# A change to a kernel

A Trainium2 kernel in raw Bass. Each change is traced through the code before it is run; then its result is given, and at the end why.

## The inputs

From the reference program:

~~~python
kernel_name = 'mk_decoder_postln_d1_seqx_r4_4fc5f6'
~~~

The reference program's inputs, by name, type and shape:

~~~text
x: float32 [2, 512, 1024]
ctx_4096: float32 [2, 1024, 1024]
L0_attn_wq: float32 [4096, 1024]
L0_attn_wk: float32 [1024, 1024]
L0_attn_wv: float32 [1024, 1024]
L0_attn_wo: float32 [1024, 4096]
L0_xattn_x1_scale: float32 [1]
L0_xattn_x1_zp: float32 [1]
L0_xattn_x2_scale: float32 [1]
L0_xattn_x2_zp: float32 [1]
L0_ffn_w_gate: float32 [2752, 1024]
L0_ffn_w_up: float32 [2752, 1024]
L0_ffn_w_down: float32 [1024, 2752]
~~~

## The kernel

This version passes the check below. Parts that the changes do not touch are left out, as marked.

~~~python
from contextlib import ExitStack
import concourse.bass as bass
from concourse import mybir
F32 = mybir.dt.float32
F32R = mybir.dt.float32r
BF16 = mybir.dt.bfloat16
U32 = mybir.dt.uint32
U8 = mybir.dt.uint8
I32 = mybir.dt.int32
ALU = mybir.AluOpType
ACT = mybir.ActivationFunctionType
AX_X = mybir.AxisListType.X
P = 128
BATCH, SEQ, DM = 2, 512, 1024
TOK = BATCH * SEQ
TILES = TOK // P
TPB = SEQ // P
DC = DM // P
HQ, HKV, HD = 32, 8, 128
GROUP = HQ // HKV
UNITS = GROUP * BATCH
# ... lines 22 to 41 left out
QUADS = (HQ + 2 * HKV) // 2
KH = DC // 2
# ... lines 44 to 52 left out
FIRST_SLOT = 5
G1, G2, G3, G4, G5, G6, G7 = range(7)
G_FIRST, G_LAST = 2, FC - 2
def wait(engine, semaphore, count):
    if not isinstance(count, int) or count > 0:
        engine.wait_ge(semaphore, count)
def build(nc, x_rows, x_cols, w_att, ctx_rows, x1_scale, x1_zp, x2_scale, x2_zp, w_gu, w_down, out):
    with ExitStack() as stack:
        def sem(name):
            return stack.enter_context(nc.semaphore(name))
# ... lines 63 to 73 left out
        ident_bf = place("ident_bf", [P, P], BF16)
# ... lines 75 to 150 left out
        x_q = place("x_q", [P, 2, DM], BF16, at_t + 8192)
        x2_whole = place("x2_whole", [P, DC, P], F32, at_t + 20480)
        ctx_sum = place("ctx_sum", [P, BATCH, DM], F32, at_r4 + 32768)
        x_qt = place("x_qt", [P, 2, DC, P], BF16, at_r4 + 40960)
        at_x = xo_at[PA11]
        xt_h = place("xt_h", [P, DC, TOK], F32R, at_x)
        xt_l = place("xt_l", [P, DC, TOK], F32R, at_x + 32768)
# ... lines 158 to 168 left out
        xb_h = place("xb_h", [P, DC, SEQ], F32R, fast(48))
        xb_l = place("xb_l", [P, DC, SEQ], F32R, fast(64))
# ... lines 171 to 175 left out
        xb_raw = place("xb_raw", [P, DC, SEQ], F32, fast(144 - 8))
# ... lines 177 to 205 left out
        def bank(i):
            return ps[:, i, :]
# ... lines 208 to 255 left out
        exp_done = sem("exp_done")
        inverted = sem("inverted")
        p_normed = sem("p_normed")
        pt_done = sem("pt_done")
        p_high = sem("p_high")
        p_low = sem("p_low")
        p_masked = sem("p_masked")
        pv_done = sem("pv_done")
        o_high = sem("o_high")
        o_low = sem("o_low")
        wo_done = sem("wo_done")
        y_added = sem("y_added")
        ctx_loaded = [sem("ctx_loaded0"), sem("ctx_loaded1")]
        ctx_scaled = sem("ctx_scaled")
        ctx_rounded = sem("ctx_rounded")
        ctx_quant = sem("ctx_quant")
        sum_done = sem("sum_done")
        sum_ready = sem("sum_ready")
        ln_step = [sem(f"ln_step{k}") for k in range(3)]
        ln_var = [sem(f"ln_var{k}") for k in range(3)]
        ln_root = [sem(f"ln_root{k}") for k in range(3)]
        ln_scale = [sem(f"ln_scale{k}") for k in range(3)]
        ln_done = [sem(f"ln_done{k}") for k in range(3)]
# ... lines 279 to 286 stand in the diff
        x1_moved = sem("x1_moved")
        cross_done = sem("cross_done")
        cross_added = sem("cross_added")
        x2_turned = sem("x2_turned")
        x2_copied = sem("x2_copied")
        x2_low = sem("x2_low")
        sizes_ready = sem("sizes_ready")
        sample_loaded = sem("sample_loaded")
        size_step = sem("size_step")
        fr_loaded = [sem("fr_loaded0"), sem("fr_loaded1")]
        fu_made = sem("fu_made")
        fu_checked = sem("fu_checked")
        fu_added = sem("fu_added")
        fu_kept = [sem("fu_kept0"), sem("fu_kept1")]
        misfit_found = sem("misfit_found")
        misfit_row = sem("misfit_row")
        misfit_sum = sem("misfit_sum")
        path_chosen = sem("path_chosen")
        stored = sem("stored")
        one_path = [sem(f"one_path{k}") for k in range(38)]
        of_fast = iter(one_path)
        x2_kept = next(of_fast)
        x2_back = [next(of_fast), next(of_fast)]
# ... lines 310 to 363 left out
        k_rows = nc.dram_tensor("k_rows", (HKV, BATCH, P, SEQ), F32).ap()
        v_rows = nc.dram_tensor("v_rows", (HKV, BATCH, P, SEQ), F32).ap()
        q_rows = nc.dram_tensor("q_rows", (HKV, GROUP, BATCH, P, SEQ), F32).ap()
        wo_high = nc.dram_tensor("wo_high", (HKV + 1, GROUP, P, DM), F32).ap()
        wo_low = nc.dram_tensor("wo_low", (HKV + 1, GROUP, P, DM), F32).ap()
# ... lines 369 to 372 left out
        def contexts(g, j, first, last):
            if not first and not last and j in (1, 3):
                return [(g * 2 + (j // 2 - 2), j // 2, g)]
            if last and 1 <= j <= 4:
                k = 2 * (HKV - 2) + j - 1
# ... lines 378 to 449 left out
        OUT_BLOCKS = HKV * 2 * TILES
        TILE_ADDED = [OUT_BLOCKS - 13, OUT_BLOCKS - 12] + [OUT_BLOCKS - 14 + 2 * t for t in range(2, TILES)]
        S1, Z1, S2, Z2, R1, R2, S12, NZ2S, NZ1S, KNZ2, SIZE_G, SIZE_U, SIZE_D, INV_G, INV_U, INV_D, SIZE_G128, SIZE_D128, TOP, TOP128, UNROUND, RAISE, FULL = range(23)
        u_gu = nc.dram_tensor("u_gu", (FC + 10, 2, P, DM), F32).ap()
        u_dn = nc.dram_tensor("u_dn", (FC + 3, P, DM), BF16).ap()
        x2_rows = nc.dram_tensor("x2_rows", (TILES, P, DM), F32).ap()
        def is_down(s):
            return s >= EARLY_GU if s < EARLY else (s - EARLY) % UNITS >= 6
        def size_of(s):
            return 2 if is_down(s) else s % 2
        def tile_of(g, s, gu, dn, gu_lead=0, lead=0):
            if s < EARLY:
                return dn[FC - EARLY_D + s - EARLY_GU + lead] if is_down(s) else gu[FC - 1 + gu_lead, s]
            j = s - EARLY
            if is_down(s):
                return dn[g * 2 + (j - 8 + lead)]
            return gu[g * 3 + (j // 2 - 3 + gu_lead), j % 2]
        def place_of(s):
            return s % 2 + (2 if s >= EARLY else 0)
        def unit_at(s):
            return f_down[place_of(s)] if is_down(s) else f_unit[place_of(s)]
        def early_tile(n, k):
            if n < UNITS_FROM or n >= UNITS_FROM + len(EARLY_STEPS) or k not in EARLY_STEPS[n - UNITS_FROM]:
                return None
            before = EARLY_STEPS[:n - UNITS_FROM]
            return sum(len(steps) for steps in before) + EARLY_STEPS[n - UNITS_FROM].index(k)
# ... lines 476 to 481 stand in the diff
        U_STEPS = 2
        def g_count(n):
            return n - (G_FIRST - 1)
        def g_at(n, k):
            if isinstance(n, int) and n == G_LAST:
                return n * 7 - 15 + (G1, G6, G2, G7, G4, G5, None, G3).index(k) + 1
            if isinstance(n, int) and n == G_LAST - 1 and k == G3:
                return g_at(G_LAST, G5) + 1
            if isinstance(n, int) and n == G_FIRST and k != G3:
                return (G1, G6, G2, G7, G5, G4).index(k) + 1
            return n * 7 + ((G1, G6, None, G2, G7, G5, G4).index(k) - 14 if k != G3 else -5)
        def s_count(n, k):
            return n * 4 + (k + 1 - 4 * G_FIRST)
        S3_SLOT, S2_SLOT, S1_SLOT, S4_SLOT = range(4)
        def sum_place(parity, k):
            return {S3_SLOT: parity, S2_SLOT: 2, S1_SLOT: 3, S4_SLOT: 4 + parity}[k]
        def g_bank(n, k):
            first = 4 if n % 2 == 0 else 0
            return bank(first + {G1: 0, G2: 0, G6: 1, G7: 1, G5: 2, G3: 2, G4: 3}[k])
        def g_weight(parity, k):
            if k in (G1, G2, G4):
                half = 0 if k == G1 else 1
# ... lines 504 to 536 left out
        def _(sp):
            def quad_source(n, row):
                if n < HKV:
                    return w_att[2 * n % HKV + row, n // (HKV // 2)]
                head = 2 * (n - HKV) + row
                return w_att[head // GROUP, 2 + head % GROUP]
            def quad_rows(n, row, b):
                if n < HKV:
                    return (k_rows, v_rows)[n // (HKV // 2)][2 * n % HKV + row, b]
                head = 2 * (n - HKV) + row
# ... lines 547 to 624 left out
            def slot(g, j, first, last):
# ... lines 626 to 645 left out
                if not first and j in (0, 2):
                    if last:
                        for odd in range(2):
                            load_context(2 * (HKV - 2) + j + odd, odd)
# ... lines 650 to 701 left out
                        keep_head(head // GROUP, head % GROUP + e, e, head + e + 1)
                        if head + 2 < HQ:
                            load_head((head + 2) // GROUP, (head + 2) % GROUP + e, e, None)
            keep_tile(None, EARLY - 1)
            for j in range(UNITS):
                slot(0, j, True, False)
            wait_kept(QUADS)
            for j in range(UNITS):
                slot(1, j, False, False)
            with sp.Fori(2, HKV - 1) as g:
                for j in range(UNITS):
                    slot(g, j, False, False)
            for j in range(UNITS):
                slot(HKV - 1, j, False, True)
            def load_chunk(n, e):
                for i in range(2):
                    sp.dma_start(plain(gq[e][:, i, :]), u_gu[n + 10, i]).then_inc(gq_loaded[e], 16)
            def load_next(n, e):
                sp.wait_ge(g_done, g_at(n - 2, G4))
                sp.wait_ge(ws_made, s_count(n, S4_SLOT) - 8)
                load_chunk(n, e)
            def keep_x2(t):
                sp.wait_ge(ln_done[1], t + 1)
# ... lines 725 to 731 stand in the diff
            path = choose(sp)
# ... lines 733 to 738 stand in the diff
                        sp.wait_ge(x2_turned, t)
                        sp.wait_ge(x2_kept, 16 * (t + 1))
                        load_chunk(e, e)
                sp.wait_ge(x2_kept, 16 * TILES)
                sp.wait_ge(whole_done, 7)
                load_chunk(2, 0)
                sp.wait_ge(whole_done, 9)
                load_chunk(3, 1)
                sp.wait_ge(early_added, 4)
                sp.wait_ge(u_product, EARLY_UNITS)
                with sp.Fori(2, D_NEAR + 2) as r:
                    for odd in range(2):
                        load_next(r * 2 + odd, odd)
                    load_down(r - 2)
                with sp.Fori(D_NEAR + 2, G_LAST // 2) as r:
                    for odd in range(2):
                        load_next(r * 2 + odd, odd)
                load_next(G_LAST, 0)
                sp.wait_ge(g_done, g_at(G_LAST, G2))
                for c in range(D_NEAR, FC - 1):
                    sp.dma_start(d_far[:, c - D_NEAR, :], u_dn[c + 3]).then_inc(ud_late[(c - D_NEAR) // 8], 16)
                sp.dma_start(d_far[P - REST:P, FC - 1 - D_NEAR, :], u_dn[FC - 1 + 3][0:REST, :]).then_inc(ud_late[1], 16)
                sp.dma_start(d_far[0:P - REST, FC - 1 - D_NEAR, :], u_dn[FC - 1 + 3][REST:P, :]).then_inc(ud_late[1], 16)
                sp.wait_ge(g_done, g_at(G_LAST, G4))
                for t in range(TILES):
                    sp.dma_start(rows2[:, t, :], x2_rows[t]).then_inc(x2_back[t // TPB], 16)
                for t in range(TILES):
                    sp.wait_ge(ln_done[2], t + 1)
# ... lines 767 to 772 stand in the diff
                    for i in range(2):
                        sp.wait_ge(f_low, c * 2 + (i - 1))
                        sp.dma_start(w_raw[:, i, :], w_gu[c, i]).then_inc(f_loaded[i], 16)
                for part in range(2):
                    for i in range(2):
                        if part == 0:
                            sp.wait_ge(f_low, 2 * FC - 1 + i)
                        else:
                            sp.wait_ge(d_low, FC - 1 + i)
                        sp.dma_start(w_raw[:, i, :], w_down[i]).then_inc(d_loaded[i], 16)
                    with sp.Fori(1, FC // 2) as c:
                        for i in range(2):
                            sp.wait_ge(d_low, c * 2 + (part * FC + i - 1))
                            sp.dma_start(w_raw[:, i, :], w_down[c * 2 + i]).then_inc(d_loaded[i], 16)
                for t in range(TILES):
                    sp.wait_ge(rows_done, t + 1)
                    sp.dma_start(out[t], resid[:, t, :]).then_inc(stored, 16)
                sp.wait_ge(stored, 16 * TILES)
        @block.tensor
        def _(pe):
            def plain_product(k, x_block, into, w, start, stop):
                xh, xl = x_operand(x_block)
                pe.wait_ge(w_low, block_count(0, w))
# ... lines 796 to 854 left out
            def turn_probs(g, j):
# ... lines 856 to 860 left out
                wait(pe, p_low, n)
# ... lines 862 to 864 left out
            def values(g, j):
# ... lines 866 to 879 left out
                last.then_inc(pv_done, 1)
            def turn_values(g, b):
                pe.wait_ge(v_loaded, g * BATCH * 16 + (b * 16 + 16))
                wait(pe, p_low, g * UNITS + b * GROUP)
# ... lines 884 to 910 left out
            def out_tile(t):
                if t == TPB:
                    pe.wait_ge(o_low, HKV * UNITS)
# ... lines 914 to 917 left out
            def slot_of(g, j, first, last):
                early = first and j < 6
                scores(g, j)
                if early:
                    for event in SLOT_PRODUCTS[j]:
                        product(*late_product(event))
                else:
                    out_slot(g, j, 0, last)
                if not first or j >= 2:
                    values(g, j - 2)
                if not first or j >= 1:
                    turn_probs(g, j - 1)
                if not early:
                    out_slot(g, j, 1, last)
                if j % GROUP == 0:
                    turn_values(g, j // GROUP)
            def sum_context(b, half):
                pe.wait_ge(ctx_quant, (b + 1) * KC)
                pe.wait_ge(cur_copied, HKV * UNITS)
                pe.wait_ge(merged, HKV * UNITS)
                wait(pe, sum_ready, b)
                for c in range(KC):
                    last = pe.matmul(bank(2 + half), ones_bf[:, :],
# ... lines 941 to 957 stand in the diff
                    pe.wait_ge(sum_ready, 1)
                    pe.wait_ge(path_chosen, 1)
                wait(pe, shift_ready, t)
                for c in range(KC):
                    last = pe.matmul(bank(5)[:, 0:1], x_qt[:, t % 2, c, :], ones_bf[:, 0:1],
                                     start=(c == 0), stop=(c == KC - 1))
                last.then_inc(rows_summed, 1)
                wait(pe, cross_added, t)
                for half in range(NH):
                    for c in range(KC):
                        last = pe.matmul(bank(half), x_qt[:, t % 2, c, :],
                                         ctx_quantised((t // TPB) * KC + c)[:, half * HALF:(half + 1) * HALF],
                                         start=(c == 0), stop=(c == KC - 1))
                last.then_inc(cross_done, 1)
            def turn_x2(t, general):
                pe.wait_ge(ln_done[1], t + 1)
                wait(pe, x2_copied, t if general else min(t, TPB))
                if not general:
                    wait(pe, x2_taken, t - TPB)
                if t == 0:
                    pe.wait_ge(sum_ready, BATCH)
                for c in range(DC):
                    last = pe.transpose(bank(2 + c // 4)[:, (c % 4) * P:(c % 4 + 1) * P],
                                        resid[:, t, c * P:(c + 1) * P], ident[:, :])
                last.then_inc(x2_turned, 1)
            def slot(i, general=False):
                if i + 2 < TILES:
# ... lines 985 to 992 stand in the diff
            plain_product(1, X11, 7, PS1, True, False)
            plain_product(2, X12, 1, PA11, True, False)
            plain_product(3, X12, 6, PS1, True, False)
            plain_product(4, X21, 0, PA12, False, True)
            plain_product(5, X21, 7, PA22, False, True)
            plain_product(6, X22, 1, PA12, False, True)
            plain_product(7, X22, 6, PA22, False, True)
            for i in FIRST_ORDER:
                product(1, i, True)
            with pe.Fori(1, HQ // 4 + 1) as r:
                for odd in range(2):
                    for i in PRODUCTS:
                        product(r * 2 + odd, i)
            for n in range(HQ // 2 + HEADS_FROM, QUADS - 2):
                for i in PRODUCTS:
                    product(n, i)
            pe.wait_ge(consts, CONSTS)
            for j in range(UNITS):
                slot_of(0, j, True, False)
            with pe.Fori(1, HKV - 1) as g:
                for j in range(UNITS):
                    slot_of(g, j, False, False)
            g = HKV - 1
# ... lines 1016 to 1029 left out
            for i in range(2, FIRST_SLOT):
# ... lines 1031 to 1093 left out
            def gate_up(pair, m):
# ... lines 1095 to 1099 left out
                for k in range(2):
                    w = 2 * i + k
                    for c in range(DC):
# ... lines 1103 to 1107 left out
                        last = pe.matmul(dst, wl, xt_h[:, c, rows], start=False, stop=(c == DC - 1))
# ... lines 1109 to 1114 left out
                    for half in range(NH):
                        if start:
                            if part == 0 and t == 0 and half == 0:
                                pe.wait_ge(v_done, 2 * FC)
                            if part == 1:
                                pe.wait_ge(dn_left if half == 0 else dn_right, t + 1)
                        cols = slice(half * HALF, (half + 1) * HALF)
                        pe.matmul(bank(t * NH + half), rows, w_h[:, slot, cols], start=start, stop=False)
                        last = pe.matmul(bank(t * NH + half), rows, w_l[:, slot, cols], start=False, stop=stop)
                    if stop:
                        last.then_inc(down_done, 1)
                if not stop:
                    last.then_inc(d_used, 1)
            path = choose(pe)
            with pe.If(path == 0):
                for i in range(FIRST_SLOT, TILES + 2):
                    slot(i)
                pe.wait_ge(y_added, OUT_BLOCKS)
                pe.wait_ge(x2_low, TPB)
                pe.wait_ge(gq_loaded[0], 32)
                first_half(6, gq[0][:, 0, :])
                first_half(7, gq[0][:, 1, :])
                slot(TILES + 2)
# ... lines 1138 to 1144 stand in the diff
                first_half(5, gq[1][:, 1, :])
                slot(TILES + 4)
                pe.wait_ge(cross_added, TILES)
                pe.wait_ge(jw_loaded, 16)
                first_half(0, jw)
                left_rest(4, gq[1][:, 0, :], 3)
                left_rest(5, gq[1][:, 1, :], 4)
                left_rest(0, jw, 5)
                pe.wait_ge(x2_taken, TPB)
                pe.wait_ge(t_low, 10)
                pe.wait_ge(u_silu, C0_LEFT + 1)
                right_product(6, gq[0][:, 0, :])
                pe.wait_ge(u_product, C0_LEFT + 1)
                right_product(7, gq[0][:, 1, :])
                right_product(2, gq[1][:, 0, :])
                right_product(3, gq[1][:, 1, :])
                pe.wait_ge(t_low, 11)
                pe.wait_ge(x2_taken, TPB + 1)
                chunk_of(2, 0, 64)
                chunk_of(3, 1, 64)
                with pe.Fori(2, G_LAST // 2 - 1) as r:
                    for odd in range(2):
                        chunk_of(r * 2 + odd, odd, r * 32 + 32)
                for n in (G_LAST - 2, G_LAST - 1):
                    chunk_of(n, n % 2, n // 2 * 32 + 32)
                n = G_LAST
                chunk_products(n, 0, n // 2 * 32 + 32, [(k, n, 0) for k in (G1, G6, G2, G7, G4, G5)] + [(G3, n - 1, 1)])
                pe.wait_ge(u_silu, left(n - 1) + 1)
                right_product(0, jw)
                chunk_products(n, 0, 0, [(G3, n, 0)])
                for t in range(2):
                    down_tile(t, t, True)
                with pe.Fori(1, TILES // 2) as r:
                    for k in range(2):
                        down_tile(r * 2 + k, k, False)
            with pe.Else():
# ... lines 1181 to 1187 stand in the diff
                for m in range(4):
                    gate_up(0, m)
                with pe.Fori(1, PAIRS) as pair:
                    for m in range(4):
                        gate_up(pair, m)
                for part in range(2):
                    off = part * (FC % 4)
                    for c in range(2):
                        down(part, c, (c + off) % 4, c == 0, False)
                    with pe.Fori(0, DN_TURNS) as r:
                        for k in range(4):
                            down(part, r * 4 + (2 + k), (2 + k + off) % 4, False, False)
                    for c in range(FC - 4, FC):
                        down(part, c, (c + off) % 4, False, c == FC - 1)
        @block.scalar
        def _(act):
            def x_split(block, c):
                x_arrived(act, block, c)
                act.activation(chunk(x_operand(block)[0], c), x_raw(block, c), ACT.Copy).then_inc(x_high, 1)
            def x_sum_split(i, c):
                act.wait_ge(x_sum, c + 1 if i == PS1 else KH + 3 * c + 1 + (PS3, PS2, PA22).index(i))
                act.activation(chunk(xo_h[i], c), chunk(xf_l[i], c), ACT.Copy).then_inc(x_high, 1)
            def plain_block(i, row, half, part):
                act.wait_ge(first_raw[part], 16)
                act.activation(wb_h[i][:, :], a_block(0, row, half), ACT.Copy).then_inc(w_high, 1)
            def plain_copy(k, into, dst):
                act.wait_ge(prod_done, 5 + k)
                act.activation(dst[:, :], bank(into), ACT.Copy).then_inc(c1_done, 1)
            def block_high(n, r, odd, i):
# ... lines 1217 to 1221 left out
                act.activation(wb_h[i][:, :], weight_source(odd, i), ACT.Copy).then_inc(w_high, 1)
            def first_sum(n):
                act.wait_ge(prod_done, product_count(n, PA11))
                act.wait_ge(c11_kept, n * 16)
                act.activation(c_1[:, :], prod_ps[PA11], ACT.Copy).then_inc(c1_done, 1)
            def first_corner(n):
                act.wait_ge(prod_done, product_count(n, PA12))
                act.wait_ge(sums_done, corner_count(n, S_3))
                act.activation(c_1[:, :], prod_ps[PA12], ACT.Copy).then_inc(c1_done, 1)
# ... lines 1231 to 1239 left out
            def query_high(g, j):
# ... lines 1241 to 1243 left out
                act.activation(q_h[:, j % 2, :], q_raw[:, :], ACT.Copy).then_inc(q_high, 1)
            def key_high(g, b):
                act.wait_ge(k_loaded, g * BATCH * 16 + (b * 16 + 16))
                wait(act, scores_done, g * UNITS + (b - 1) * GROUP)
                act.activation(k_h[b % BATCH][:, :], k_raw[:, :], ACT.Copy).then_inc(k_high, 1)
            def value_high(g, b):
                act.wait_ge(vt_done, g * BATCH + (b + 1))
                wait(act, pv_done, g * UNITS + (b - 1) * GROUP)
                act.activation(v_h[b][:, :, :], qt(turn_ps), ACT.Copy).then_inc(v_high, 1)
            def copy_current(g, j):
# ... lines 1254 to 1256 left out
                act.activation(prob[:, j % 2, 1:TPB, :], score_ps[:, 1:TPB, P:2 * P], ACT.Copy).then_inc(cur_copied, 1)
# ... lines 1258 to 1265 left out
            def probs_high(g, j):
# ... lines 1267 to 1269 left out
                act.activation(pt_h[:, :, :], qt(turn_ps), ACT.Copy).then_inc(p_high, 1)
            def sums_high(g, j):
                n = g * UNITS + j
                par, b, h = unit(j)
                act.wait_ge(pv_done, n + 1)
# ... lines 1275 to 1279 left out
                act.activation(o_h[b][:, h, :], o_ps, ACT.Copy).then_inc(o_high, 1)
            def head_high(n, e):
# ... lines 1282 to 1289 left out
                act.activation(wp_h[e][:, :], wp_raw[e][:, :], ACT.Copy).then_inc(wp_high, 1)
            def make_tile(g, s):
# ... lines 1292 to 1298 left out
                act.activation(unit_at(s)[:, :], f_raw[place_of(s)][:, :], ACT.Copy, scale=param(INV_G + size_of(s))).then_inc(fu_made, 1)
# ... lines 1300 to 1397 left out
                    query_high(0, 0)
            act.wait_ge(fu_kept[0], 16 * EARLY // 2)
            for j in range(UNITS):
                slot_of(0, j, True, False)
            with act.Fori(1, HKV - 1) as g:
                for j in range(UNITS):
                    slot_of(g, j, False, False)
            for j in range(UNITS):
                slot_of(HKV - 1, j, False, True)
            def root(k, t):
                act.wait_ge(ln_var[k], t + 1)
                act.activation(ln_of(k, t)[:, 15:16], ln_of(k, t)[:, 14:15], ACT.Sqrt).then_inc(ln_root[k], 1)
            def normed(k, t):
                act.wait_ge(ln_scale[k], t + 1)
                x = rows2 if k == 2 else resid
                act.activation(x[:, t, :], x[:, t, :], ACT.Identity, bias=ln_of(k, t)[:, 20:21],
                               scale=ln_of(k, t)[:, 19:20]).then_inc(ln_done[k], 1)
            def scale_rows(t):
                act.wait_ge(ln_done[0], t + 1)
                if t == 0:
                    act.wait_ge(misfit_row, 1)
                    for e in range(2):
                        act.wait_ge(fu_kept[e], 16 * U_TILES // 2)
# ... lines 1421 to 1431 stand in the diff
                act.activation(shift[:, t % 2, :], bank(5)[:, 0:1], ACT.Copy, scale=param(NZ2S)).then_inc(shift_ready, 1)
            def columns_high(t):
                act.wait_ge(x2_turned, t + 1)
                if t == 0:
                    act.wait_ge(ctx_quant, BATCH * KC)
                act.activation(xt_h[:, :, t * P:(t + 1) * P], ps[:, 2:4, :].rearrange("p a (c q) -> p (a c) q", q=P),
                               ACT.Copy)
            def columns_whole(t):
                wait(act, x2_low, t)
                act.activation(x2_whole[:, :, :], ps[:, 2:4, :].rearrange("p a (c q) -> p (a c) q", q=P),
                               ACT.Copy).then_inc(x2_copied, 1)
            def left_high(t):
                act.wait_ge(x2_turned, t + 1)
                if t == 0:
                    act.wait_ge(ctx_quant, BATCH * KC)
                act.activation(xb_h[:, :, t * P:(t + 1) * P], ps[:, 2:4, :].rearrange("p a (c q) -> p (a c) q", q=P),
                               ACT.Copy)
            def left_whole(t):
                act.activation(xb_raw[:, :, t * P:(t + 1) * P], ps[:, 2:4, :].rearrange("p a (c q) -> p (a c) q", q=P),
                               ACT.Copy).then_inc(x2_copied, 1)
            def right_high(t):
                act.wait_ge(x2_turned, t + 1)
                cols = slice((t - TPB) * P, (t - TPB + 1) * P)
                act.activation(x22_h[:, :, cols], bank(3).rearrange("p (c q) -> p c q", q=P), ACT.Copy).then_inc(x22_high, 1)
            def mixed_high(t, of, to, n, made):
                cols = slice((t - TPB) * P, (t - TPB + 1) * P)
                act.wait_ge(t_made, (t - TPB) * 4 + made)
                act.activation(t_h[:, to * KH:(to + n) * KH, cols], t_f[:, of * KH:(of + n) * KH, cols], ACT.Copy).then_inc(t_high, 1)
            def keep_early(k, source):
                act.wait_ge(half_done, k + 1)
                if k == 0:
                    act.wait_ge(x_quant, TILES)
                dst = early[:, k, :] if k < 4 else c_j[:, :]
                act.activation(dst, bank(source), ACT.Copy).then_inc(early_kept, 1)
            def fast_slot(i):
                t = i - 5
                if i < TILES + 4:
                    root(1, i - 4)
                if i < TILES + 1:
                    normed(0, i - 1)
                if t < TPB:
                    left_high(t)
                else:
                    right_high(t)
                if i < TILES + 3:
# ... lines 1477 to 1484 stand in the diff
                if i == TILES + 4:
                    keep_early(2, 4)
                    keep_early(3, 5)
                if t < TPB:
                    left_whole(t)
                    if i < TILES:
                        root(0, i)
                    normed(1, i - 4)
                    return
                if i < TILES + 4:
                    normed(1, i - 4)
# ... lines 1496 to 1502 stand in the diff
            def slot(i):
                if 4 <= i < TILES + 4:
                    root(1, i - 4)
                if 1 <= i < TILES + 1:
                    normed(0, i - 1)
                if 5 <= i < TILES + 5:
                    columns_high(i - 5)
                if 3 <= i < TILES + 3:
# ... lines 1511 to 1518 stand in the diff
                    root(0, i)
                if 4 <= i < TILES + 4:
                    normed(1, i - 4)
            g = HKV - 1
            sums_high(g, 6)
            probs_high(g, 7)
            slot(0)
            sums_high(g, 7)
            for i in range(1, FIRST_SLOT):
                slot(i)
            def unit_silu(u, e, source):
                wait(act, u_signed, u - 1)
                act.activation(u_act[:, e, :], source, ACT.Silu, scale=param(SIZE_G128)).then_inc(u_silu, 1)
            def joined_silu(u, e, source):
                wait(act, u_signed, u - 1)
                act.activation(u_act[P - REST:P, e, :], source[0:REST, :], ACT.Silu,
                               scale=param(SIZE_G128)[0:REST, :]).then_inc(u_silu, 1)
            def unit_size(u, e):
                act.wait_ge(u_product, u + 1)
                act.activation(u_size[:, e, :], u_val[:, e, :], ACT.Abs)
                act.activation(u_act[:, e, :], u_val[:, e, :], ACT.Sign).then_inc(u_sized, 1)
            def unit_store(u, e, c, b):
# ... lines 1541 to 1546 left out
            def early_units():
                act.wait_ge(whole_done, 1)
                act.wait_ge(cross_done, TILES)
# ... lines 1550 to 1569 left out
            def keep_p1(n, parity):
                act.wait_ge(g_done, g_at(n, G1))
                wait(act, u3_made, g_count(n) - 1)
                act.activation(c_p1[:, :], g_bank(parity, G1), ACT.Copy).then_inc(p1_kept, 1)
# ... lines 1574 to 1633 left out
            def gate_act_pair(pair, last):
                for m in range(4):
                    gate_act(pair, m)
                    if m >= 2 and not last:
                        for i in range(2):
                            act.wait_ge(f_loaded[i], pair * 32 + (32 + 16 * (m - 2) + 16))
                            act.activation(w_h[:, 2 * (m - 2) + i, :], w_raw[:, i, :], ACT.Copy).then_inc(f_high, 1)
            def down_high(part, c, i, slot, fresh):
# ... lines 1642 to 1651 left out
                act.activation(w_h[:, slot, :], w_raw[:, i, :], ACT.Copy).then_inc(d_high, 1)
# ... lines 1653 to 1656 left out
            def copy_left(part, t):
# ... lines 1658 to 1660 left out
                act.activation(dn_v[:, t, 0:HALF], bank(t * NH), ACT.Copy).then_inc(dn_left, 1)
# ... lines 1662 to 1665 left out
            with act.If(path == 0):
                for i in range(FIRST_SLOT, TILES + 5):
# ... lines 1668 to 1688 left out
            with act.Else():
                for i in range(FIRST_SLOT, TILES + 5):
                    slot(i)
                act.wait_ge(wo_done, OUT_BLOCKS)
                for c in range(2):
                    for i in range(2):
                        act.wait_ge(f_loaded[i], c * 16 + 16)
                        act.activation(w_h[:, 2 * c + i, :], w_raw[:, i, :], ACT.Copy).then_inc(f_high, 1)
# ... lines 1697 to 1719 left out
        def _(pool):
# ... lines 1721 to 1735 left out
            pool.tensor_copy(ident_bf[:, :], ident[:, :]).then_inc(consts, 1)
# ... lines 1737 to 1756 left out
            def mask_probs(g, j):
                n = g * UNITS + j
                pool.wait_ge(p_low, n + 1)
                wait(pool, pv_done, n)
# ... lines 1761 to 1782 left out
            for i in PRODUCTS:
                behind(2, 0, i)
            with pool.Fori(1, HQ // 4 + 1) as r:
                for odd in range(2):
                    for i in PRODUCTS:
                        behind(r * 2 + (odd + 1), 1 - odd, i)
                        if i in (PS2, PA22):
                            head_low(r * 2 + odd, int(i == PA22))
            for n in range(HQ // 2 + HEADS_FROM, QUADS - 4):
                for i in PRODUCTS:
                    behind(n + 1, (n + 1) % 2, i)
            for n in range(QUADS - 4, QUADS - 2):
                for i in PRODUCTS:
                    behind(n + 1, (n + 1) % 2, i)
                if n == QUADS - 4:
                    key_low(0, 0)
                    query_low(0, 0)
            for j in range(UNITS):
                slot_of(0, j, True, False)
            with pool.Fori(1, HKV - 1) as g:
                for j in range(UNITS):
                    slot_of(g, j, False, False)
            for j in range(UNITS):
# ... lines 1806 to 1812 stand in the diff
                cols = slice((t - TPB) * P, (t - TPB + 1) * P)
                pool.wait_ge(t_high, (t - TPB) * 3 + high)
                pool.wait_ge(t_made, (t - TPB) * 4 + made)
                pool.tensor_tensor(t_l[:, of * KH:(of + n) * KH, cols], t_f[:, of * KH:(of + n) * KH, cols],
                                   plain(t_h[:, to * KH:(to + n) * KH, cols]), ALU.subtract).then_inc(t_low, 1)
            def slot(i, general):
                if not general and 6 <= i < TPB + 6:
                    cols = slice((i - 6) * P, (i - 5) * P)
                    pool.wait_ge(x2_copied, i - 5)
                    pool.tensor_tensor(xb_l[:, :, cols], xb_raw[:, :, cols], plain(xb_h[:, :, cols]),
                                       ALU.subtract).then_inc(x2_low, 1)
                if not general and TPB + 6 <= i < TILES + 6:
                    t = i - 6
                    mixed_low(t, T1L, T1H, 1, 1, 2)
                    mixed_low(t, T2L, T2H, 1, 2, 4)
                    if t < TILES - 1:
                        mixed_low(t, T3L, T3H, 2, 3, 4)
                if general and 6 <= i < LOW_BY_POOL + 6:
                    rows = slice((i - 6) * P, (i - 5) * P)
                    pool.wait_ge(x2_copied, i - 5)
                    pool.tensor_tensor(xt_l[:, :, rows], x2_whole[:, :, :], xt_h[:, :, rows].bitcast(F32),
                                       ALU.subtract).then_inc(x2_low, 1)
                if 2 <= i < TILES + 2:
# ... lines 1836 to 1845 left out
            mask_probs(HKV - 1, 7)
            for i in range(2, FIRST_SLOT + 1):
                quantise_rows(i - 2)
                slot(i, False)
            def rest_of_slots(end, general):
                for i in range(FIRST_SLOT + 1, end):
# ... lines 1852 to 1914 left out
            with pool.Else():
                rest_of_slots(max(LOW_BY_POOL + 6, TILES + 3), True)
                pool.wait_ge(cross_done, TILES)
# ... lines 1918 to 1930 left out
        def _(dve):
# ... lines 1932 to 2032 left out
            def probs_low(g, j):
                dve.wait_ge(p_high, g * UNITS + (j + 1))
                dve.tensor_tensor(pt_l[:, :, :], qt(turn_ps), plain(pt_h[:, :, :]), ALU.subtract).then_inc(p_low, 1)
# ... lines 2036 to 2183 left out
            with dve.Fori(1, HKV - 1) as g:
                for j in range(UNITS):
                    slot_of(g, j, False, False)
            for j in range(UNITS):
                slot_of(HKV - 1, j, False, True)
# ... lines 2189 to 2230 left out
            def cross_add(t):
                dve.wait_ge(cross_done, t + 1)
# ... lines 2233 to 2245 left out
            def mix_columns(t):
                s = t - TPB
                cols = slice(s * P, (s + 1) * P)
                raw1, raw2 = xb_raw[:, 0:KH, cols], xb_raw[:, KH:DC, cols]
# ... lines 2250 to 2303 left out
            g = HKV - 1
# ... lines 2305 to 2313 left out
            for i in range(1, FIRST_SLOT):
# ... lines 2315 to 2332 left out
                                         scalar=param(SIZE_U)[REST:P, :], in1=u_act[P - REST:P, e, :],
                                         op0=ALU.mult, op1=ALU.mult).then_inc(u_product, 1)
            def unit_truncate(u, e):
                sizes = u_size[:, e, :]
                def then(k, instruction):
                    instruction.then_inc(u_step, 1)
                    dve.wait_ge(u_step, u * U_STEPS + k)
                dve.wait_ge(u_sized, u + 1)
                halves = sizes.bitcast(U32)
                then(1, dve.tensor_scalar(sizes, sizes, 0.25, HALVES - 0.25, ALU.max, ALU.add))
                then(2, dve.tensor_scalar(halves, halves, 1, 1, ALU.logical_shift_right, ALU.logical_shift_left))
                dve.scalar_tensor_tensor(out=sizes, in0=sizes, scalar=HALVES, in1=u_act[:, e, :], op0=ALU.subtract,
                                         op1=ALU.mult).then_inc(u_signed, 1)
            def early_add(k, source):
                whole = {0: 6, 1: 7, 2: 8, 3: 9, 4: 10}[k]
                dst = early[:, k, :] if k < 4 else c_j[:, :]
                dve.wait_ge(whole_done, whole)
                dve.wait_ge(early_kept, k + 1)
                dve.tensor_tensor(dst, bank(source), dst, ALU.add).then_inc(early_added, 1)
            def early_units():
                dve.wait_ge(whole_done, 2)
                dve.wait_ge(cross_done, TILES)
                dve.wait_ge(x1_columns, TILES)
# ... lines 2356 to 2362 stand in the diff
                early_add(0, 6)
                early_add(1, 7)
                unit_truncate(J_LEFT, 0)
                dve.wait_ge(early_added, 2)
                unit_product(C0_RIGHT, 1, early[:, 1, :])
                early_add(2, 2)
                early_add(3, 3)
                unit_truncate(C0_RIGHT, 1)
                dve.wait_ge(early_added, 4)
                unit_product(C1_RIGHT, 0, early[:, 3, :])
            def second_sum2(n, parity):
                dve.wait_ge(g_done, g_at(n, G6))
                dve.wait_ge(p1_kept, g_count(n))
                wait(dve, u_silu, right(n) - 3)
                dve.tensor_tensor(c_u2[:, parity, :], g_bank(parity, G6), c_p1[:, :], ALU.add).then_inc(u2_made, 1)
            def third_sum2(n, parity):
                dve.wait_ge(g_done, g_at(n, G7))
                dve.tensor_tensor(c_u3[:, :], g_bank(parity, G7), c_p1[:, :], ALU.add).then_inc(u3_made, 1)
            def right_up(n, parity, dst):
                dve.wait_ge(g_done, g_at(n, G5))
                dve.wait_ge(u3_made, g_count(n))
                dve.tensor_tensor(dst[:, :], g_bank(parity, G5), c_u3[:, :], ALU.add).then_inc(up_right, 1)
            def left_up(n, parity, dst):
# ... lines 2386 to 2501 left out
            with dve.If(path == 0):
                for i in range(FIRST_SLOT, TILES + 5):
# ... lines 2504 to 2526 left out
            with dve.Else():
                for i in range(FIRST_SLOT, TILES + 5):
# ... lines 2529 to 2541 left out
def kernel(x, ctx_4096, L0_attn_wq, L0_attn_wk, L0_attn_wv, L0_attn_wo, L0_xattn_x1_scale, L0_xattn_x1_zp,
# ... lines 2543 to 2549 left out
    def by_depth(w):
        n = w.shape[0] // P
        return w.reshape(n, P, DC, P).transpose(0, 3, 2, 1).reshape(n, P, DM)
    q_tiles = by_depth(wq).reshape(HKV, GROUP, P, DM)
    k_tiles = by_depth(wk).reshape(HKV, 1, P, DM)
    v_tiles = by_depth(wv).reshape(HKV, 1, P, DM)
    o_tiles = wo.T.reshape(HKV, GROUP, P, DM)
    pad = ((0, FC * P - FFN), (0, 0))
    arrays = {
        "x_rows": x.reshape(TILES, P, DM),
        "x_cols": x.reshape(TOK, DM).T.reshape(DC, P, TOK),
# ... lines 2561 to 2576 left out
~~~

## The check

Each version is built for the chip and then run in the instruction-level simulator with its race detector on. The run must end, and the outputs must be finite and agree with the reference within bounds. A version can fail by a data race, a semaphore race, a deadlock, NaN or inf, wrong values, a read of memory that it has not written, or a refusal by the build. The simulator fills memory that was never written with NaN and refuses most reads of bytes that still belong to an earlier tile.

## Change 1, to the kernel above

~~~diff
--- before.py
+++ after.py
@@ -279,8 +279,7 @@
         x_scaled_done = sem("x_scaled_done")
         x_rounded = sem("x_rounded")
         x_quant = sem("x_quant")
-        xq_turned = sem("xq_turned")
-        xq_ready = sem("xq_ready")
+        xq_turned = [sem("xq_turned0"), sem("xq_turned1")]
         rows_summed = sem("rows_summed")
         shift_ready = sem("shift_ready")
         x1_columns = sem("x1_columns")
@@ -476,6 +475,7 @@
         def param(i):
             return prm[:, i:i + 1]
         CONSTS = 10
+        XQ_DMA = 16
         DN_TURNS = (FC - 6) // 4
         assert FC % 4 == 2 and DN_TURNS == TPB
         PAIRS = FC // 2
@@ -725,7 +725,15 @@
                 sp.dma_start(x2_rows[t], resid[:, t, :]).then_inc(x2_kept, 16)
             def load_down(c):
                 sp.dma_start(d_near[:, c, :], u_dn[c + 3]).then_inc(ud_loaded, 16)
+            def turn_rows(t):
+                sp.wait_ge(x_quant, t + 1)
+                if t == 0:
+                    sp.wait_ge(pv_done, HKV * UNITS)
+                wait(sp, cross_done, t - 1)
+                sp.dma_start(x_qt[:, t % 2, :, :], x_q[:, t % 2, :], transpose=True).then_inc(xq_turned[t % 2], 16)
             keep_tile(HKV - 1, EARLY + UNITS - 1)
+            for t in range(FIRST_SLOT - 1):
+                turn_rows(t)
             sp.wait_ge(wo_done, OUT_BLOCKS)
             for e in range(2):
                 sp.wait_ge(fu_kept[e], 16 * U_TILES // 2)
@@ -733,6 +741,8 @@
             with sp.If(path == 0):
                 sp.dma_start(plain(jw[:, :]), u_gu[FC - 1 + 10, 0]).then_inc(jw_loaded, 16)
                 for t in range(TILES):
+                    if t + FIRST_SLOT - 1 < TILES:
+                        turn_rows(t + FIRST_SLOT - 1)
                     keep_x2(t)
                     if t in (2, 4):
                         e = t // 2 - 1
@@ -767,6 +777,8 @@
                     sp.dma_start(out[t], rows2[:, t, :]).then_inc(stored, 16)
                 sp.wait_ge(stored, 16 * TILES)
             with sp.Else():
+                for t in range(FIRST_SLOT - 1, TILES):
+                    turn_rows(t)
                 for i in range(2):
                     sp.dma_start(w_raw[:, i, :], w_gu[0, i]).then_inc(f_loaded[i], 16)
                 with sp.Fori(1, FC) as c:
@@ -941,17 +953,8 @@
                                      ctx_quantised(b * KC + c)[:, half * HALF:(half + 1) * HALF],
                                      start=(c == 0), stop=(c == KC - 1))
                 last.then_inc(sum_done, 1)
-            turned_bf = bank(4).bitcast(BF16)
-            def turn_quantised(t):
-                pe.wait_ge(x_quant, t + 1)
-                if t == 0:
-                    pe.wait_ge(p_low, HKV * UNITS)
-                wait(pe, xq_ready, t)
-                for c in range(DC):
-                    last = pe.transpose(turned_bf[:, c * P:(c + 1) * P], x_q[:, t % 2, c * P:(c + 1) * P], ident_bf[:, :])
-                last.then_inc(xq_turned, 1)
             def cross(t):
-                pe.wait_ge(xq_ready, t + 1)
+                pe.wait_ge(xq_turned[t % 2], (t // 2 + 1) * XQ_DMA)
                 if t == 0:
                     pe.wait_ge(o_low, HKV * UNITS)
                     pe.wait_ge(y_added, OUT_BLOCKS - 12)
@@ -985,8 +988,6 @@
                     out_tile(i + 2)
                 if 5 <= i < TILES + 5:
                     turn_x2(i - 5, general)
-                if 2 <= i < TILES + 2:
-                    turn_quantised(i - 2)
                 if 3 <= i < TILES + 3:
                     cross(i - 3)
             plain_product(0, X11, 0, PA11, True, False)
@@ -1138,7 +1139,7 @@
                 left_rest(6, gq[0][:, 0, :], 1)
                 left_rest(7, gq[0][:, 1, :], 2)
                 slot(TILES + 3)
-                pe.wait_ge(xq_ready, TILES)
+                pe.wait_ge(p_low, HKV * UNITS)
                 pe.wait_ge(shift_ready, TILES)
                 pe.wait_ge(gq_loaded[1], 32)
                 first_half(4, gq[1][:, 0, :])
@@ -1181,7 +1182,7 @@
                 for i in range(FIRST_SLOT, TILES + 5):
                     slot(i, True)
                 pe.wait_ge(y_added, OUT_BLOCKS)
-                pe.wait_ge(xq_ready, TILES)
+                pe.wait_ge(p_low, HKV * UNITS)
                 pe.wait_ge(shift_ready, TILES)
                 pe.wait_ge(cross_added, TILES)
                 pe.wait_ge(x2_low, TILES)
@@ -1421,11 +1422,6 @@
                 wait(act, x_quant, t - 1)
                 act.activation(x_scaled[:, t % 2, :], resid[:, t, :], ACT.Relu,
                                bias=param(Z1), scale=param(R1)).then_inc(x_scaled_done, 1)
-            def copy_turned(t):
-                act.wait_ge(xq_turned, t + 1)
-                wait(act, cross_done, t - 1)
-                act.activation(x_qt[:, t % 2], bank(4).bitcast(BF16).rearrange("p (c q) -> p c q", c=DC),
-                               ACT.Copy).then_inc(xq_ready, 1)
             def row_shift(t):
                 act.wait_ge(rows_summed, t + 1)
                 wait(act, x1_moved, t - 1)
@@ -1477,8 +1473,6 @@
                     row_shift(i - 3)
                 if i < TILES + 1:
                     scale_rows(i - 1)
-                if i < TILES + 2:
-                    copy_turned(i - 2)
                 if i == TILES + 2:
                     keep_early(0, 6)
                     keep_early(1, 7)
@@ -1496,7 +1490,8 @@
                 mixed_high(t, T1L, T1H, 1, 1)
                 mixed_high(t, T2L, T2H, 1, 2)
                 if i == TILES + 4:
-                    act.wait_ge(xq_turned, TILES)
+                    for turned in xq_turned:
+                        act.wait_ge(turned, TILES // 2 * XQ_DMA)
                     keep_early(4, 0)
                     act.activation(ln[:, 0, 21:22], ln[:, 0, 20:21], ACT.Silu)
                 mixed_high(t, T3L, T3H, 2, 4)
@@ -1511,8 +1506,6 @@
                     row_shift(i - 3)
                 if 1 <= i < TILES + 1:
                     scale_rows(i - 1)
-                if 2 <= i < TILES + 2:
-                    copy_turned(i - 2)
                 if 5 <= i < TILES + 5:
                     columns_whole(i - 5)
                 if i < TILES:
@@ -1806,7 +1799,7 @@
                 slot_of(HKV - 1, j, False, True)
             def quantise_rows(t):
                 pool.wait_ge(x_rounded, t + 1)
-                wait(pool, xq_turned, t - 1)
+                wait(pool, xq_turned[t % 2], t // 2 * XQ_DMA)
                 pool.tensor_scalar(x_q[:, t % 2, :], x_scaled[:, t % 2, :], 1.0, -(ROUND + CENTRE), ALU.mult,
                                    ALU.add).then_inc(x_quant, 1)
             def mixed_low(t, of, to, n, high, made):
@@ -2356,7 +2349,8 @@
                 unit_product(C0_LEFT, 0, bank(7))
                 dve.wait_ge(whole_done, 4)
                 unit_product(C1_LEFT, 1, bank(5))
-                dve.wait_ge(xq_turned, TILES)
+                for turned in xq_turned:
+                    dve.wait_ge(turned, TILES // 2 * XQ_DMA)
                 unit_truncate(C0_LEFT, 0)
                 joined_product(J_LEFT, 0, bank(0))
                 unit_truncate(C1_LEFT, 1)
~~~

### Trace

1. Hunks in order.
- Semaphores: `xq_turned` becomes a list of two, `xq_ready` goes; the total is unchanged.
- `XQ_DMA = 16`.
- SP gets `turn_rows(t)`: a DMA with `transpose=True` from `x_q[:, t % 2, :]` into `x_qt[:, t % 2, :, :]`. Rows 0 to 3 come before `wo_done`.
- Fast path on SP: rows 4 to 7 are placed ahead of `keep_x2(0..3)`.
- General path on SP: rows 4 to 7 come before the first `w_raw` loads.
- PE: `turn_quantised` (bank 4) is removed, `cross` waits on `xq_turned[t % 2]`, and the slot call goes.
- PE, both paths: `xq_ready` is replaced by `p_low >= HKV * UNITS`.
- ACT: `copy_turned` and its two calls go; the wait before `keep_early(4, 0)` covers both semaphores.
- Pool: `quantise_rows` waits on `xq_turned[t % 2]`.
- DVE: `early_units` waits on both semaphores.

2. Is the new operand legal? `x_q` is BF16 `[128, 2, 1024]`, so the source is `[128, 1024]` in SBUF. `x_qt` is BF16 and the destination is `[128, 8, 128]`, also in SBUF. The Trainium skill's DMA page asks for HWDGE, an SBUF destination, 2-byte elements, partitions a multiple of 16 and 32-byte alignment. SP is HWDGE; 128 is a multiple of 16; `x_qt` slots are 2048 bytes apart and the offset 40960 is a multiple of 32 (the base `at_r4` is left out). The removed pair gave `x_qt[p, c, q] = x_q[q, c*128 + p]`. A transpose to 1024 rows folded as eight blocks of 128 gives the same mapping. The Trainium skill does not say how a three-dimensional destination is folded, so some risk stays on the builder.

3. Can two transpose streams corrupt each other? The Trainium skill's DMA page warns of transposes in flight from different streams. Every new transpose is issued from SP, and no printed line issues another from ACT or GpSimd. Nothing is found here.

4. Who writes `x_q` before the DMA reads it? Pool: `.then_inc(x_quant, 1)`. SP waits `x_quant >= t + 1`. For t = 0 that is 1, for t = 4 it is 5, for t = 7 it is 8. The read follows its write.

5. Who overwrites `x_q` after it? `wait(pool, xq_turned[t % 2], t // 2 * XQ_DMA)`. t = 0 and 1: count 0, no wait, first use of the slots. t = 2: semaphore 0 at 16, the finish of row 0. t = 5: semaphore 1 at 32, rows 1 and 3. t = 7: semaphore 1 at 48, rows 1, 3 and 5. Each is exactly row t − 2 in the same slot.

6. Can two DMAs in flight fill one count? Row t + 2 goes on the same semaphore. It is issued after `x_quant >= t + 3`, and Pool gives that only after the full count of row t. So at most one DMA is in flight per semaphore; the two-row overlap is on different semaphores. A partial count cannot be met by mixed increments.

7. Is `x_qt` read by PE before it lands, or overwritten while read? `pe.wait_ge(xq_turned[t % 2], (t // 2 + 1) * XQ_DMA)`: t = 0 needs 16 on 0, t = 3 needs 32 on 1, t = 7 needs 64 on 1. Overwriting: SP's `wait(sp, cross_done, t - 1)` for row 2 is 1, meaning `cross(0)` is over. For row 7 it is 6, meaning `cross(5)`. The row-sum matmuls reading the same slot precede the cross matmuls in PE order, and matmuls finish in order. This closes.

8. First write of `x_qt` against what lay there before. The old writer was ACT after `xq_turned >= 1`. The new DMA waits `pv_done >= HKV * UNITS` and `x_quant >= 1`. The `x_quant` chain runs through `x_scaled_done` on ACT, whose `scale_rows(0)` is in slot 1, after `sums_high(g, 7)`, and through Pool after `mask_probs(HKV - 1, 7)`. Thus the attention reads by PE `values` and the ACT and Pool work of the last unit come first. What lies at `at_r4 + 40960` is left out. The old ordering also passed `out_tile(4)` on PE, so if an output-tile operand lay there the new order would be weaker. However, `out_tile(6)` and `out_tile(7)` ran after the old write, so an operand common to all tiles could not have lain there.

9. Does SP block itself before the path choice? Rows 2 and 3 need `cross_done` 1 and 2. `cross(0)` waits `path_chosen >= 1`. Could SP be needed to choose the path? In the earlier code SP waited `wo_done >= OUT_BLOCKS` before `choose(sp)`. PE reaches `out_tile(7)` only in slot 5, after `cross(0)` in slot 3. So `path_chosen` did not depend on SP beyond `keep_tile(HKV - 1, ...)`, which still precedes row 0. `cross(1)` is in slot 4, before PE's choice. Rows 0 to 3 are therefore reachable.

10. Pool at that time: `quantise_rows(3)` runs with i = 5, within `range(2, FIRST_SLOT + 1)`, and needs row 1 only. ACT's `scale_rows(0)` needs `fu_kept`, stored by SP before `turn_rows(0)`. No cycle here.

11. After the choice, fast path. t = 0: row 4 needs `x_quant` 5 and `cross_done` 3; `cross(2)` is PE slot 5 and uses row 2, already issued. t = 1: row 5 needs `cross_done` 4, PE slot 6, row 3. t = 2: row 6, then `keep_x2(2)`, `x2_turned >= 2` (slot 6) and `load_chunk(0, 0)`. t = 3: row 7 needs `cross_done` 6, `cross(5)` in slot 8, which uses row 5. Before row 7 SP needs `ln_done[1] >= 3`, which ACT gives in its slot 6 after cross of tile 2. PE waits `gq_loaded[0]` only after slot 9, so it cannot hold row 7 up. Order closes.

12. General path: rows 4 to 7 use the same counts. The `w_raw` loads merely come later, and ACT, PE and Pool finish their slots without `f_loaded`. No cycle.

13. Waits that left with the removed blocks. Bank 4 was read by `copy_turned`; that access no longer exists, and the last older reader there should be DVE's `probs_low`, covered by `p_low`. `first_half(4, ...)` waits for exactly that count, and so does the general path.

14. Do later tenants of `x_q` lose ACT's order? `keep_early(0..3)` used to follow `copy_turned(7)`, hence row 7's read. Now `keep_early(0)` waits `x_quant >= TILES`, which does not cover the DMA read. Does `early` share bytes with `x_q`? Its placement is left out. The `x_quant` wait is a protection of what Pool reads, `x_scaled`, rather than of `x_q`. The separate `xq_turned` wait, already in the old code, comes only before `keep_early(4, 0)` (`c_j`), and DVE has another before its truncation. Both wait `TILES // 2 * 16 = 64`, four rows each. The printed lines point to `x_q` being guarded there.

15. ACT elsewhere: `shift` slots wait `x1_moved`, `x_scaled` waits `x_quant`, bank 5 waits `shift_ready`; none relied on `copy_turned`. In the general path `w_h` is written after `columns_high(7)`, whose `x2_turned >= 8` comes after `cross(7)` on PE, hence after row 7.

16. Forecast: the riskiest new access is the DMA write into `x_qt`. From row 2 on it is closed by `wait(sp, cross_done, t - 1)`. What remains is the unseen overlay of step 8, the one in step 14 and the builder's view of the three-dimensional transpose. No fault follows from printed lines; a pass is the likely result.

Verdict before the run: it passes the check (chance of passing: 68 in 100).

### Result

The version passed the check. It also gave the right result on a Trainium2 chip.

## Why change 1 passed

A near version failed with a semaphore race:

~~~text
SemaphoreRace: SP (I-1080) increments semaphore 192:xq_turned from 16 to 32 and is not ordered after PE (I-4171)'s wait for it >= 16, which can be met by SP (I-1078) (incremented it to 16) and also by this update: on hardware the wait may pass after either.
~~~

From that version to this one:

~~~diff
--- before.py
+++ after.py
@@ -280,5 +280,5 @@
         x_rounded = sem("x_rounded")
         x_quant = sem("x_quant")
-        xq_turned = sem("xq_turned")
+        xq_turned = [sem("xq_turned0"), sem("xq_turned1")]
         rows_summed = sem("rows_summed")
         shift_ready = sem("shift_ready")
@@ -731,5 +731,5 @@
                     sp.wait_ge(pv_done, HKV * UNITS)
                 wait(sp, cross_done, t - 1)
-                sp.dma_start(x_qt[:, t % 2, :, :], x_q[:, t % 2, :], transpose=True).then_inc(xq_turned, 16)
+                sp.dma_start(x_qt[:, t % 2, :, :], x_q[:, t % 2, :], transpose=True).then_inc(xq_turned[t % 2], 16)
             keep_tile(HKV - 1, EARLY + UNITS - 1)
             for t in range(FIRST_SLOT - 1):
@@ -955,5 +955,5 @@
                 last.then_inc(sum_done, 1)
             def cross(t):
-                pe.wait_ge(xq_turned, t * XQ_DMA + XQ_DMA)
+                pe.wait_ge(xq_turned[t % 2], (t // 2 + 1) * XQ_DMA)
                 if t == 0:
                     pe.wait_ge(o_low, HKV * UNITS)
@@ -1491,5 +1491,6 @@
                 mixed_high(t, T2L, T2H, 1, 2)
                 if i == TILES + 4:
-                    act.wait_ge(xq_turned, TILES * XQ_DMA)
+                    for turned in xq_turned:
+                        act.wait_ge(turned, TILES // 2 * XQ_DMA)
                     keep_early(4, 0)
                     act.activation(ln[:, 0, 21:22], ln[:, 0, 20:21], ACT.Silu)
@@ -1799,5 +1800,5 @@
             def quantise_rows(t):
                 pool.wait_ge(x_rounded, t + 1)
-                wait(pool, xq_turned, (t - 1) * XQ_DMA)
+                wait(pool, xq_turned[t % 2], t // 2 * XQ_DMA)
                 pool.tensor_scalar(x_q[:, t % 2, :], x_scaled[:, t % 2, :], 1.0, -(ROUND + CENTRE), ALU.mult,
                                    ALU.add).then_inc(x_quant, 1)
@@ -2349,5 +2350,6 @@
                 dve.wait_ge(whole_done, 4)
                 unit_product(C1_LEFT, 1, bank(5))
-                dve.wait_ge(xq_turned, TILES * XQ_DMA)
+                for turned in xq_turned:
+                    dve.wait_ge(turned, TILES // 2 * XQ_DMA)
                 unit_truncate(C0_LEFT, 0)
                 joined_product(J_LEFT, 0, bank(0))
~~~

The place most likely to break is the completion count of the new transposes. Two may be in flight: row 1 needs only `x_quant >= 2`, because `wait(sp, cross_done, t - 1)` asks for 0 at t = 1, and later rows ask only that the row before last is consumed. With one semaphore, PE's wait for 16 could be met by increments of either row. That is what the near version's message reports: SP's I-1080 raises `xq_turned` from 16 to 32, unordered after PE's I-4171 wait for >= 16. These are likely row 1's transpose and `cross(0)`'s wait.

The line that keeps this version right is `.then_inc(xq_turned[t % 2], 16)`, with `pe.wait_ge(xq_turned[t % 2], (t // 2 + 1) * XQ_DMA)`. Row t + 2 on the same semaphore is issued after `x_quant >= t + 3`, which Pool reaches only after its own wait for row t's full count; `cross_done >= t + 1` also puts it after PE's wait for row t. ACT and DVE wait for 64 on each, the final value.

The rule comes from the message and from the Trainium skill's DMA page: one semaphore per in-flight slot, because engine increments of two DMAs can fill one count.

The trace in hindsight. The forecast was right. Step 6 decided it, with steps 5 and 7: one DMA in flight per semaphore, and counts 16, 32, 64 recount correctly.

Step 11 is true but incomplete in "ACT gives in its slot 6 after cross of tile 2": `normed(1, i - 4)` for tile 2 is at i = 6, where `row_shift(3)` follows row sums of tile 3, in PE slot 6, after `cross(2)` in slot 5. The ordering needs tile 3's row sums, which row 3 serves, so no cycle follows.

The result settles the three-dimensional transpose of step 2 and the overlays of steps 8 and 14 for this run. Steps 8, 13 and 14 rested partly on left-out lines or a guess.

To carry over. When a compute copy becomes a DMA into two alternating slots, check whether two transfers can be in flight on one semaphore, and give each slot its own semaphore with counts recomputed for every waiter.
